# A change to a kernel

A Trainium2 kernel in Tile for eight cores. Each change is traced through the code before it is run; then its result is given, and at the end why.

## The inputs

The reference program's inputs, by name, type and shape, before any split over the cores:

~~~text
x: bfloat16 [32, 512, 64]
adj: bfloat16 [512, 512]
L0_gnn_weight_self: bfloat16 [64, 64]
L0_gnn_weight_neighbor: bfloat16 [64, 64]
L0_gnn_bias: bfloat16 [64]
L1_gnn_net_params: bfloat16 [8192]
L2_gnn_W: bfloat16 [64, 64]
L2_gnn_a: bfloat16 [128]
L3_gnn_Wh: bfloat16 [8, 64, 128]
L3_gnn_bh: bfloat16 [8, 128]
L3_gnn_W_out: bfloat16 [1024, 64]
L3_gnn_b_out: bfloat16 [64]
~~~

## The kernel

This version passes the check below. Lines that stand in the diff are not repeated here, as marked.

~~~python
from concourse import mybir, bass
from concourse.masks import make_identity
F32 = mybir.dt.float32
BF = mybir.dt.bfloat16
F16 = mybir.dt.float16
AF = mybir.ActivationFunctionType
ALU = mybir.AluOpType
AX = mybir.AxisListType
P = 128
T = 4
N = 512
F = 64
H = 8
D = 128
NB = 4
BIG2 = -9000000000000000.0
BIG3 = -1e16
def input_shard_spec():
    return {"x": (("core_a", "core_b", "hbm"), None, None)}
def kernel(tc, ins, outs):
    nc = tc.nc
    V, S, G, PE = nc.vector, nc.scalar, nc.gpsimd, nc.tensor
    out = outs[0]
    with (
        tc.sbuf_pool(name="const", bufs=1) as cp,
# ... lines 26 to 207 stand in the diff
            V.tensor_tensor(dst, po[:, :, 0:F], r[:].unsqueeze(2).to_broadcast([P, T, F]), ALU.mult)
        def adj_mul(h):
            pa = ps_a.tile([P, N], F32, name="pa")
            for j in range(T):
                PE.matmul(pa[:], h[:, j, :], adjT[:, j, :], start=(j == 0), stop=(j == T - 1))
# ... lines 213 to 218 stand in the diff
            hT = wp.tile([P, N], F16, name="hT")
            transpose_pair(h2d, hT, idh, F16)
# ... lines 221 to 227 stand in the diff
                PE.matmul(o, ts[:, t * P:(t + 1) * P], bWn[:].rearrange("p b f -> p (b f)"), start=False, stop=False)
# ... lines 229 to 400 stand in the diff
~~~

## The check

Each version is built for the chip and then run in the instruction-level simulator with its race detector on. The run must end, and the outputs must be finite and agree with the reference within bounds. A version can fail by a data race, a semaphore race, a deadlock, NaN or inf, wrong values, a read of memory that it has not written, or a refusal by the build. The simulator fills memory that was never written with NaN and refuses most reads of bytes that still belong to an earlier tile. Tile gives a tile its slot at its first write; tiles of one tag take their slots in the order in which the code first writes them, while other ready work may be reordered; a deadlock over slots is found when the kernel is built. The race detector takes semaphore waits and drains, with what follows from them, as order. Queue order serves between TensorE's matmuls and transposes, except in the row-tile case below; on another engine it does not order a compute instruction's write after an earlier compute instruction's read, whatever the distance. It also counts as data races, when nothing orders them, two engines on one PSUM bank and 32-partition quadrant, reads included; two matmuls from different row tiles of one tiling mode into one bank and quadrant; and two Pool instructions in which different Q7 cores both read or both write the same 16 partitions, the cores being counted from each operand's start partition. A wait on an engine's compute instruction covers its earlier compute instructions. Most reads of SBUF or PSUM bytes last written under another tensor's name are refused, padding included.

## Change 1, to the kernel above

~~~diff
--- before.py
+++ after.py
@@ -26,182 +26,161 @@
         tc.sbuf_pool(name="state", bufs=1) as sp,
         tc.sbuf_pool(name="work", bufs=2) as wp,
         tc.sbuf_pool(name="small", bufs=4) as mp,
-        tc.psum_pool(name="ps_s", bufs=3) as ps_s,
-        tc.psum_pool(name="ps_t", bufs=2) as ps_t,
+        tc.psum_pool(name="ps_s", bufs=5) as ps_s,
         tc.psum_pool(name="ps_a", bufs=2) as ps_a,
         tc.psum_pool(name="ps_o", bufs=1) as ps_o,
     ):
         S.preload_act_table_set("natural_log_exp_and_others")
-        adjn = cp.tile([P, T, N], BF, name="adjn")
+        adjn = wp.tile([P, T, N], BF, name="pts", bufs=3)
         nc.sync.dma_start(out=adjn[:], in_=ins["adj"][:, :].rearrange("(p t) m -> p t m", t=T))
         xin = cp.tile([P, NB, T, F], BF, name="xin")
-        nc.scalar.dma_start(out=xin[:], in_=ins["x"][:, :, :].rearrange("b (p t) f -> p b t f", t=T))
-        Wn = cp.tile([P, F], BF, name="Wn")
-        Ws = cp.tile([P, F], BF, name="Ws")
-        W1 = cp.tile([P, 2, F], BF, name="W1")
+        nc.gpsimd.dma_start(out=xin[:], in_=ins["x"][:, :, :].rearrange("b (p t) f -> p b t f", t=T))
+        bWs = cp.tile([P, 2, F], BF, name="bWs")
+        bWn = cp.tile([P, 2, F], BF, name="bWn")
+        bW1 = cp.tile([P, 2, 2, F], BF, name="bW1")
+        V.memset(bWs[:], 0.0)
+        V.memset(bWn[:], 0.0)
+        V.memset(bW1[:], 0.0)
         npv = ins["L1_gnn_net_params"][:].rearrange("(l f g) -> f l g", l=2, f=F)
-        W2 = cp.tile([F, 2, F], BF, name="W2")
         WhP = cp.tile([P, H // 2, D], BF, name="WhP")
         wv = ins["L3_gnn_Wh"][:, :, :].rearrange("(i two) c d -> two c i d", two=2)
-        for h in range(2):
-            sl = slice(h * F, (h + 1) * F)
-            nc.sync.dma_start(out=Wn[sl, :], in_=ins["L0_gnn_weight_neighbor"][:, :])
-            nc.sync.dma_start(out=Ws[sl, :], in_=ins["L0_gnn_weight_self"][:, :])
-            nc.sync.dma_start(out=W1[sl, :, :], in_=npv)
-            nc.sync.dma_start(out=WhP[sl, :, :], in_=wv[h])
-            nc.scalar.dma_start(out=W2[:, h, :], in_=ins["L2_gnn_W"][:, :])
         b0 = cp.tile([1, 2, F], BF, name="b0")
         b0v = ins["L0_gnn_bias"][:].rearrange("(o f) -> o f", o=1)
         for h in range(2):
-            nc.scalar.dma_start(out=b0[:, h, :], in_=b0v)
+            sl = slice(h * F, (h + 1) * F)
+            nc.sync.dma_start(out=bWs[sl, h, :], in_=ins["L0_gnn_weight_self"][:, :])
+            nc.sync.dma_start(out=bWn[sl, h, :], in_=ins["L0_gnn_weight_neighbor"][:, :])
+            nc.sync.dma_start(out=b0[:, h, :], in_=b0v)
+        for h in range(2):
+            nc.sync.dma_start(out=bW1[h * F:(h + 1) * F, :, h, :], in_=npv)
+        W2 = cp.tile([F, F], BF, name="W2")
+        nc.sync.dma_start(out=W2[:], in_=ins["L2_gnn_W"][:, :])
         a2 = cp.tile([F, 2], BF, name="a2")
         with nc.allow_non_contiguous_dma("small"):
-            nc.scalar.dma_start(out=a2[:], in_=ins["L2_gnn_a"][:].rearrange("(k f) -> f k", k=2))
+            nc.sync.dma_start(out=a2[:], in_=ins["L2_gnn_a"][:].rearrange("(k f) -> f k", k=2))
+        for h in range(2):
+            nc.sync.dma_start(out=WhP[h * F:(h + 1) * F, :, :], in_=wv[h])
         bhn = cp.tile([H, D], BF, name="bhn")
-        nc.scalar.dma_start(out=bhn[:], in_=ins["L3_gnn_bh"][:, :])
+        nc.sync.dma_start(out=bhn[:], in_=ins["L3_gnn_bh"][:, :])
         Wout = cp.tile([P, H, F], BF, name="Wout")
-        nc.scalar.dma_start(out=Wout[:], in_=ins["L3_gnn_W_out"][:, :].rearrange("(h d) f -> d h f", h=H))
+        nc.sync.dma_start(out=Wout[:], in_=ins["L3_gnn_W_out"][:, :].rearrange("(h d) f -> d h f", h=H))
         bout = cp.tile([P, F], BF, name="bout")
-        nc.scalar.dma_start(out=bout[:], in_=ins["L3_gnn_b_out"][:].rearrange("(o f) -> o f", o=1).to_broadcast([P, F]))
+        nc.sync.dma_start(out=bout[:], in_=ins["L3_gnn_b_out"][:].rearrange("(o f) -> o f", o=1).to_broadcast([P, F]))
         idf = cp.tile([P, P], F32, name="idf")
         make_identity(nc, idf[:])
         idb = cp.tile([P, P], BF, name="idb")
         V.tensor_copy(idb[:], idf[:])
         idh = cp.tile([P, P], F16, name="idh")
         V.tensor_copy(idh[:], idf[:])
-        nid = cp.tile([P, P], BF, name="nid")
-        V.tensor_scalar(nid[:], idf[:], BIG3, None, ALU.mult)
         ones = cp.tile([1, P], BF, name="ones")
         V.memset(ones[:], 1.0)
         eps = cp.tile([P, 1], F32, name="eps")
         V.memset(eps[:], 1e-5)
-        def blockdiag(name, src, cols=F):
-            t = cp.tile([P, 2, cols], BF, name=name)
-            G.memset(t[:], 0.0)
-            G.tensor_copy(t[0:F, 0, :], src[0:F, :])
-            G.tensor_copy(t[F:P, 1, :], src[F:P, :])
-            return t
-        bWn = blockdiag("bWn", Wn)
-        bWs = blockdiag("bWs", Ws)
-        bW1 = [blockdiag("bW1%d" % i, W1[:, i, :]) for i in range(2)]
-        adjp = cp.tile([P, T, N], BF, name="adjp")
-        for t in range(T):
-            V.tensor_copy(adjp[:, t, :].rearrange("p (j q) -> p j q", j=T),
-                          adjn[:, t, :].rearrange("p (q j) -> p j q", j=T))
+        adjv = adjn[:].rearrange("p t (q j) -> p t j q", j=T)
         adjT = cp.tile([P, T, N], BF, name="adjT")
         for j in range(T):
-            pt = ps_t.tile([P, 2 * N], BF, name="pt")
-            for t in range(T):
-                PE.transpose(pt[:, t * P:(t + 1) * P], adjp[:, t, j * P:(j + 1) * P], idb[:])
+            pt = ps_s.tile([P, 2 * N], BF, name="pq")
+            for t in range(T):
+                PE.transpose(pt[:, t * P:(t + 1) * P], adjv[:, t, j, :], idb[:])
             if j % 2:
                 V.tensor_copy(adjT[:, j, :], pt[:, 0:N])
             else:
                 S.copy(adjT[:, j, :], pt[:, 0:N])
-        mask3 = cp.tile([P, T, N], F16, name="mask3")
-        V.tensor_scalar(mask3[:], adjp[:], 0.0, None, ALU.is_equal)
+        adjp = cp.tile([P, T, N], BF, name="adjp")
+        mask3 = wp.tile([P, T, N], F16, name="p", bufs=3)
         mask3b = cp.tile([P, T, N], BF, name="mask3b")
-        V.tensor_copy(mask3b[:], mask3[:])
         adjm = cp.tile([P, T, N], BF, name="adjm")
-        V.tensor_tensor(adjm[:], adjp[:], mask3b[:], ALU.add)
         mb2 = cp.tile([P, T, N], BF, name="mb2")
-        V.tensor_scalar(mb2[:], adjp[:], 0.0, BIG2, ALU.is_le, ALU.mult)
+        nid = cp.tile([P, P], BF, name="nid")
         W2T = cp.tile([P, 2, F], BF, name="W2T")
-        G.memset(W2T[:], 0.0)
-        pt = ps_t.tile([P, 2 * N], BF, name="pt")
-        PE.transpose(pt[:, 0:F], W2[:].rearrange("o k f -> o (k f)"), idb[0:F, 0:F])
-        V.tensor_copy(W2T[0:F, 0, :], pt[0:F, 0:F])
-        V.tensor_copy(W2T[F:P, 1, :], pt[F:P, 0:F])
-        pa = ps_a.tile([P, N], F32, name="pa")
-        PE.matmul(pa[:, 0:2], W2[:].rearrange("o k f -> o (k f)"), a2[:], start=True, stop=True)
         wa1 = cp.tile([P, 2], F16, name="wa1")
-        V.memset(wa1[:], 0.0)
-        V.tensor_copy(wa1[0:F, 0:1], pa[0:F, 0:1])
-        V.tensor_copy(wa1[F:P, 1:2], pa[F:P, 0:1])
-        wa2c = cp.tile([P, 1], F32, name="wa2c")
-        V.tensor_copy(wa2c[:], pa[:, 1:2])
         wa2 = cp.tile([P, P], F16, name="wa2")
-        V.tensor_copy(wa2[:], wa2c[:].to_broadcast([P, P]))
         bhT = cp.tile([P, H], F32, name="bhT")
-        pt = ps_t.tile([P, 2 * N], BF, name="pt")
-        PE.transpose(pt[:, 0:H], bhn[:], idb[0:H, 0:H])
-        V.tensor_scalar(bhT[:], pt[:, 0:H], 0.99, None, ALU.mult)
-        bhb = cp.tile([P, H], BF, name="bhb")
-        V.tensor_copy(bhb[:], pt[:, 0:H])
         crow = cp.tile([1, F], BF, name="crow")
-        pa = ps_a.tile([P, N], F32, name="pa")
-        for h in range(H):
-            PE.matmul(pa[0:1, 0:F], bhb[:, h:h + 1], Wout[:, h, :], start=(h == 0), stop=(h == H - 1))
-        V.tensor_scalar(crow[:], pa[0:1, 0:F], 0.01, None, ALU.mult)
         M = cp.tile([P, H // 2, F], BF, name="M")
         A = cp.tile([F, H // 2, P], BF, name="A")
-        for i in range(H // 2):
-            pt = ps_t.tile([P, 2 * N], BF, name="pt")
-            PE.transpose(pt[:, 0:P], WhP[:, i, :], idb[:])
-            wt = wp.tile([P, P], BF, name="wt")
-            V.tensor_copy(wt[:], pt[:, 0:P])
-            pa = ps_a.tile([P, N], F32, name="pa")
-            for h in range(2):
-                sl = slice(h * F, (h + 1) * F)
-                PE.matmul(pa[0:F, sl], wt[:, sl], wt[:, sl], start=True, stop=True)
-            V.tensor_copy(A[:, i, :], pa[0:F, 0:P])
-            pa = ps_a.tile([P, N], F32, name="pa")
-            for h in range(2):
-                sl = slice(h * F, (h + 1) * F)
-                PE.matmul(pa[sl, 0:F], wt[:, sl], Wout[:, 2 * i + h, :], start=True, stop=True)
-            V.tensor_scalar(M[:, i, :], pa[:, 0:F], 0.01, None, ALU.mult)
         rhs = [[cp.tile([P, 8, N], F16, name="rhs%d%d" % (k, e)) for e in range(2)] for k in range(2)]
         Z = [[cp.tile([P, N], BF, name="z%d%d" % (k, e)) for e in range(2)] for k in range(2)]
-        for k in range(2):
-            for e in range(2):
-                dst = slice(F, P) if e == 0 else slice(0, F)
-                rv = rhs[k][e][dst, :, :].rearrange("p (t o) n -> p t o n", o=2)
-                for o in range(2):
-                    nc.sync.dma_start(out=rv[:, :, o, :], in_=mask3[o * F:(o + 1) * F, :, :])
-                lo = F if e == 0 else 0
-                V.tensor_copy(Z[k][e][dst, :].rearrange("p (k n) -> p k n", n=F),
-                              nid[dst, lo:lo + F].unsqueeze(1).to_broadcast([F, 8, F]))
+        def setup_l2():
+            for t in range(T):
+                V.tensor_copy(adjp[:, t, :].rearrange("p (j q) -> p j q", j=T), adjv[:, t])
+            V.tensor_scalar(mb2[:], adjp[:], 0.0, BIG2, ALU.is_le, ALU.mult)
+            G.memset(W2T[:], 0.0)
+            G.memset(wa1[:], 0.0)
+            W2d = wp.tile([F, 2, F], BF, name="W2d", bufs=1)
+            G.tensor_copy(W2d[:], W2[:].unsqueeze(1).to_broadcast([F, 2, F]))
+            pt = ps_s.tile([P, 2 * N], BF, name="pq")
+            PE.transpose(pt[:, 0:F], W2d[:].rearrange("o k f -> o (k f)"), idb[0:F, 0:F])
+            S.copy(W2T[0:F, 0, :], pt[0:F, 0:F])
+            S.copy(W2T[F:P, 1, :], pt[F:P, 0:F])
+            pa = ps_s.tile([P, N], F32, name="pq")
+            PE.matmul(pa[:, 0:2], W2d[:].rearrange("o k f -> o (k f)"), a2[:], start=True, stop=True)
+            S.copy(wa1[0:F, 0:1], pa[0:F, 0:1])
+            S.copy(wa1[F:P, 1:2], pa[F:P, 0:1])
+            wa2c = mp.tile([P, 1], F32, name="wa2c", bufs=1)
+            S.copy(wa2c[:], pa[:, 1:2])
+            G.tensor_copy(wa2[:], wa2c[:].to_broadcast([P, P]))
+        def setup_l3():
+            V.tensor_scalar(mask3[:], adjp[:], 0.0, None, ALU.is_equal)
+            V.tensor_scalar(nid[:], idf[:], BIG3, None, ALU.mult)
+            for k in range(2):
+                for e in range(2):
+                    dst = slice(F, P) if e == 0 else slice(0, F)
+                    rv = rhs[k][e][dst, :, :].rearrange("p (t o) n -> p t o n", o=2)
+                    for o in range(2):
+                        nc.sync.dma_start(out=rv[:, :, o, :], in_=mask3[o * F:(o + 1) * F, :, :])
+                    lo = F if e == 0 else 0
+                    V.tensor_copy(Z[k][e][dst, :].rearrange("p (k n) -> p k n", n=F),
+                                  nid[dst, lo:lo + F].unsqueeze(1).to_broadcast([F, 8, F]))
+            V.tensor_scalar(mask3b[:], adjp[:], 0.0, None, ALU.is_equal)
+            V.tensor_tensor(adjm[:], adjp[:], mask3b[:], ALU.add)
+            pt = ps_s.tile([P, 2 * N], BF, name="pq")
+            PE.transpose(pt[:, 0:H], bhn[:], idb[0:H, 0:H])
+            bhb = mp.tile([P, H], BF, name="bhb", bufs=1)
+            V.tensor_copy(bhb[:], pt[:, 0:H])
+            V.tensor_scalar(bhT[:], pt[:, 0:H], 0.99, None, ALU.mult)
+            pa = ps_s.tile([P, N], F32, name="pq")
+            for h in range(H):
+                PE.matmul(pa[0:1, 0:F], bhb[:, h:h + 1], Wout[:, h, :], start=(h == 0), stop=(h == H - 1))
+            V.tensor_scalar(crow[:], pa[0:1, 0:F], 0.01, None, ALU.mult)
+            pt = ps_s.tile([P, 2 * N], BF, name="pq")
+            for i in range(H // 2):
+                PE.transpose(pt[:, i * P:(i + 1) * P], WhP[:, i, :], idb[:])
+            wt = wp.tile([P, N], BF, name="wt", bufs=1)
+            V.tensor_copy(wt[:], pt[:, 0:N])
+            pa = ps_s.tile([P, N], F32, name="pq")
+            pm = ps_s.tile([P, N], F32, name="pq")
+            for h in range(H):
+                w = wt[:, h * F:(h + 1) * F]
+                PE.matmul(pa[0:F, h * F:(h + 1) * F], w, w, start=True, stop=True)
+                PE.matmul(pm[(h % 2) * F:(h % 2 + 1) * F, (h // 2) * F:(h // 2 + 1) * F], w, Wout[:, h, :], start=True, stop=True)
+            V.tensor_copy(A[:].rearrange("c i d -> c (i d)"), pa[0:F, :])
+            V.tensor_scalar(M[:].rearrange("p i f -> p (i f)"), pm[:, 0:H // 2 * F], 0.01, None, ALU.mult)
         def layernorm(xv, hv, nb):
             g = nb * T
-            s = mp.tile([P, g], F32, name="ln_s")
-            V.tensor_reduce(s[:].rearrange("p (b t) -> p b t", t=T), xv, axis=AX.X, op=ALU.add)
-            nm = mp.tile([P, g], F32, name="ln_m")
-            V.tensor_scalar(nm[:], s[:], -1.0 / F, None, ALU.mult)
-            c = wp.tile([P, g, F], F32, name="ln_c")
-            cv = c[:].rearrange("p (b t) f -> p b t f", t=T)
-            V.tensor_tensor(cv, xv, nm[:].rearrange("p (b t) -> p b t", t=T).unsqueeze(3).to_broadcast([P, nb, T, F]), ALU.add)
-            sq = wp.tile([P, g, F], F32, name="ln_q")
-            S.activation(sq[:], c[:], AF.Square)
-            v = mp.tile([P, g], F32, name="ln_v")
-            V.tensor_reduce(v[:], sq[:], axis=AX.X, op=ALU.add)
+            st = mp.tile([P, g, 6], F32, name="ln_s")
+            mv = mp.tile([P, nb, T, 2], F32, name="ln_m")
+            for b in range(nb):
+                for t in range(T):
+                    V.bn_stats(st[:, b * T + t, :], xv[:, b, t, :])
+            for b in range(nb):
+                for t in range(T):
+                    V.bn_aggr(mv[:, b, t, :], st[:, b * T + t, :])
             lv = mp.tile([P, g], F32, name="ln_l")
-            S.activation(lv[:], v[:], AF.Ln, bias=eps[:], scale=1.0 / F)
+            S.activation(lv[:].rearrange("p (b t) -> p b t", t=T), mv[:, :, :, 1], AF.Ln, bias=eps[:])
             r = mp.tile([P, g], F32, name="ln_r")
             S.activation(r[:], lv[:], AF.Exp, scale=-0.5)
+            c = wp.tile([P, g, F], F32, name="ln_c")
+            V.tensor_tensor(c[:].rearrange("p (b t) f -> p b t f", t=T), xv,
+                            mv[:, :, :, 0:1].to_broadcast([P, nb, T, F]), ALU.subtract)
             for b in range(nb):
                 V.scalar_tensor_tensor(hv[:, b], c[:, b * T:(b + 1) * T, :], 0.0,
                                        r[:, b * T:(b + 1) * T].unsqueeze(2).to_broadcast([P, T, F]), ALU.max, ALU.mult)
         def transpose_pair(src, dst, idn, dt):
-            pt = ps_t.tile([P, 2 * N], dt, name="pt")
+            pt = ps_a.tile([P, 2 * N], dt, name="pa")
             for t in range(T):
                 PE.transpose(pt[:, t * P:(t + 1) * P], src[:, t, :], idn[:])
             V.tensor_copy(dst[:], pt[:, 0:N])
-        def attend(p, rv):
-            pts = wp.tile([P, T, T, P], F16, name="pts", bufs=2)
-            for u in range(2):
-                pt = ps_t.tile([P, 2 * N], F16, name="pt")
-                for t in range(2):
-                    for j in range(T):
-                        PE.transpose(pt[:, (t * T + j) * P:(t * T + j + 1) * P], p[:, 2 * u + t, j * P:(j + 1) * P], idh[:])
-                dv = pts[:, 2 * u:2 * u + 2, :, :].rearrange("p t j n -> p (t j n)")
-                if u:
-                    S.copy(dv, pt[:])
-                else:
-                    V.tensor_copy(dv, pt[:])
-            po = ps_o.tile([P, T, F + 1], F32, name="po")
-            for t in range(T):
-                for j in range(T):
-                    PE.matmul(po[:, t, :], pts[:, t, j, :], rv[:, j, :], start=(j == 0), stop=(j == T - 1))
-            return po
         def normalise(po, dst):
             r = mp.tile([P, T], F32, name="rec")
             V.reciprocal(r[:], po[:, :, F])
@@ -213,6 +192,7 @@
             return pa
         def prologue(k):
             xv = xin[:, 2 * k:2 * k + 2]
+            yield
             h = wp.tile([P, T, 2, F], F16, name="h")
             layernorm(xv, h[:].rearrange("p t b f -> p b t f"), 2)
             h2d = h[:].rearrange("p t b f -> p t (b f)")
@@ -221,7 +201,7 @@
             pa = adj_mul(h2d)
             ts = wp.tile([P, N], F16, name="ts")
             S.copy(ts[:], pa[:])
-            po = ps_a.tile([P, T, 2, F], F32, name="pa")
+            po = ps_s.tile([P, T, 2, F], F32, name="pq")
             for t in range(T):
                 o = po[:, t].rearrange("p b f -> p (b f)")
                 PE.matmul(o, hT[:, t * P:(t + 1) * P], bWs[:].rearrange("p b f -> p (b f)"), start=True, stop=False)
@@ -229,172 +209,307 @@
                 PE.matmul(o, ones[:], b0[:].rearrange("p b f -> p (b f)"), start=False, stop=True)
             x1 = sp.tile([P, 2, T, F], F32, name="x1_%d" % k)
             V.tensor_tensor(x1[:], xv, po[:].rearrange("p t b f -> p b t f"), ALU.add)
+            yield
             h = wp.tile([P, T, 2, F], F16, name="h")
             layernorm(x1[:], h[:].rearrange("p t b f -> p b t f"), 2)
             pa = adj_mul(h[:].rearrange("p t b f -> p t (b f)"))
             ts = wp.tile([P, N], F16, name="ts")
             S.copy(ts[:], pa[:])
-            po = ps_a.tile([P, T, 2, F], F32, name="pa")
+            po = ps_s.tile([P, T, 2, F], F32, name="pq")
             for t in range(T):
                 PE.matmul(po[:, t].rearrange("p b f -> p (b f)"), ts[:, t * P:(t + 1) * P],
-                          bW1[0][:].rearrange("p b f -> p (b f)"), start=True, stop=True)
+                          bW1[:, 0].rearrange("p b f -> p (b f)"), start=True, stop=True)
+            yield
             z = wp.tile([P, T, P], BF, name="z")
             S.activation(z[:], po[:].rearrange("p t b f -> p t (b f)"), AF.Relu)
             pa = adj_mul(z)
             tz = wp.tile([P, N], BF, name="tz")
             S.copy(tz[:], pa[:])
-            po = ps_a.tile([P, T, 2, F], F32, name="pa")
+            po = ps_s.tile([P, T, 2, F], F32, name="pq")
             for t in range(T):
                 PE.matmul(po[:, t].rearrange("p b f -> p (b f)"), tz[:, t * P:(t + 1) * P],
-                          bW1[1][:].rearrange("p b f -> p (b f)"), start=True, stop=True)
+                          bW1[:, 1].rearrange("p b f -> p (b f)"), start=True, stop=True)
             x2 = sp.tile([P, 2, T, F], F32, name="x2_%d" % k)
             for b in range(2):
                 V.scalar_tensor_tensor(x2[:, b], po[:, :, b, :], 0.0, x1[:, b], ALU.max, ALU.add)
+            yield
             h = wp.tile([P, T, 2, F], F16, name="h")
             layernorm(x2[:], h[:].rearrange("p t b f -> p b t f"), 2)
             hT = wp.tile([P, N], F16, name="hT")
             transpose_pair(h[:].rearrange("p t b f -> p t (b f)"), hT, idh, F16)
-            po = ps_a.tile([P, T, 2, F], F32, name="pa")
+            po = ps_s.tile([P, T, 2, F], F32, name="pq")
             for t in range(T):
                 PE.matmul(po[:, t].rearrange("p b f -> p (b f)"), hT[:, t * P:(t + 1) * P],
                           W2T[:].rearrange("p b f -> p (b f)"), start=True, stop=True)
             wh = wp.tile([P, 2, T, F + 1], F16, name="wh")
             G.memset(wh[:, :, :, F:F + 1], 1.0)
             S.copy(wh[:, :, :, 0:F].rearrange("p b t f -> p t b f"), po[:])
-            pe1 = ps_a.tile([P, T, 2], F32, name="pa")
+            pe1 = ps_s.tile([P, T, 2], F32, name="pq")
             for t in range(T):
                 PE.matmul(pe1[:, t, :], hT[:, t * P:(t + 1) * P], wa1[:], start=True, stop=True)
             e1 = mp.tile([P, 2, T], F32, name="e1")
             V.tensor_copy(e1[:].rearrange("p b t -> p t b"), pe1[:])
             x3 = sp.tile([P, 2, T, F], F32, name="x3_%d" % k)
-            for b in range(2):
-                sl = slice(b * F, (b + 1) * F)
-                pb = ps_a.tile([P, N], F32, name="pa")
-                PE.matmul(pb[:], wa2[sl, :], hT[sl, :], start=True, stop=True)
-                mx = mp.tile([P, T], F32, name="mx2")
-                lg = [wp.tile([P, N], F32, name="sc", bufs=10) for t in range(T)]
-                for t in range(T):
-                    V.tensor_tensor_reduce(lg[t][:], pb[:], mb2[:, t, :], 1.0, -3.0e38, ALU.add, ALU.max, mx[:, t:t + 1])
+            st[k] = (x2, hT, wh, e1, x3)
+            yield
+        tasks = {}
+        def add(slot, fn, prio=3):
+            tasks.setdefault(slot, []).append((prio, fn))
+        taken = set()
+        def add_back(u, g, rv, done):
+            while taken & {g, g + 1, g + 2}:
+                g += 1
+            taken.update((g, g + 1, g + 2))
+            def av(ts):
+                if 0 in ts:
+                    u.po = ps_o.tile([P, T, F + 1], F32, name="po")
+                for t in ts:
+                    for j in range(T):
+                        PE.matmul(u.po[:, t, :], u.pts[:, t * T + j, :], rv()[:, j, :], start=(j == 0), stop=(j == T - 1))
+            add(g, lambda: av((0, 1)))
+            add(g + 1, lambda: av((2,)))
+            add(g + 2, lambda: (av((3,)), done()))
+            return g
+        def add_transpose(u, g, dma):
+            if dma:
+                def go():
+                    u.pts = wp.tile([P, T * T, P], F16, name="pts", bufs=3)
+                    nc.sync.dma_start_transpose(out=u.pts[:], in_=u.p[:].rearrange("p t m -> p (t m)"))
+                add(g, go, 2)
+                return g + 6
+            def half(v):
+                if v == 0:
+                    u.pts = wp.tile([P, T * T, P], F16, name="pts", bufs=3)
+                pt = ps_s.tile([P, 2 * N], F16, name="pq")
+                for c in range(8):
+                    t, j = 2 * v + c // T, c % T
+                    PE.transpose(pt[:, c * P:(c + 1) * P], u.p[:, t, j * P:(j + 1) * P], idh[:])
+                dv = u.pts[:, 8 * v:8 * v + 8, :].rearrange("p c n -> p (c n)")
+                if v:
+                    S.copy(dv, pt[:])
+                else:
+                    V.tensor_copy(dv, pt[:])
+            add(g, lambda: half(0))
+            add(g + 2, lambda: half(1))
+            return g + 3
+        class Obj:
+            pass
+        def soft(u, t):
+            if t == 0:
+                u.p = wp.tile([P, T, N], F16, name="p", bufs=3)
+            pq = u.pq[t]
+            mx = mp.tile([P, 1], F32, name="mx", bufs=8)
+            V.tensor_tensor_reduce(pq[:], pq[:], adjm[:, t, :], 1.0, -3.0e38, ALU.mult, ALU.max, mx[:])
+            nm = mp.tile([P, 1], F32, name="nm", bufs=8)
+            G.tensor_scalar(nm[:], mx[:], -1.0, None, ALU.mult)
+            S.activation(u.p[:, t, :], pq[:], AF.Exp, bias=nm[:])
+        LEAD = 2
+        def l2_unit(b, g, dma):
+            u = Obj()
+            x2, hT, wh, e1, x3 = st[b // 2]
+            e1 = e1[:, b % 2]
+            x2, x3, wh = x2[:, b % 2], x3[:, b % 2], wh[:, b % 2]
+            def pre():
+                sl = slice((b % 2) * F, (b % 2 + 1) * F)
+                u.pb = ps_a.tile([P, N], F32, name="pa")
+                PE.matmul(u.pb[:], wa2[sl, :], hT[sl, :], start=True, stop=True)
+                u.lg = [wp.tile([P, N], F32, name="lg", bufs=7) for t in range(T)]
+                u.mx = mp.tile([P, T], F32, name="mx2")
+            def mid():
                 m1 = mp.tile([P, T], F32, name="m1")
-                V.tensor_tensor(m1[:], mx[:], e1[:, b], ALU.add)
+                V.tensor_tensor(m1[:], u.mx[:], e1, ALU.add)
                 m2 = mp.tile([P, T], F32, name="m2")
                 V.scalar_tensor_tensor(m2[:], m1[:], 0.2, m1[:], ALU.mult, ALU.max)
-                nm = mp.tile([P, T], F32, name="nm2")
-                V.tensor_scalar(nm[:], m2[:], -1.0, None, ALU.mult)
-                c1 = mp.tile([P, T], F32, name="c1")
-                V.tensor_tensor(c1[:], e1[:, b], nm[:], ALU.add)
-                c2 = mp.tile([P, T], F32, name="c2")
-                V.scalar_tensor_tensor(c2[:], e1[:, b], 0.2, nm[:], ALU.mult, ALU.add)
-                p = wp.tile([P, T, N], F16, name="p")
-                pb2 = wp.tile([P, T, N], F16, name="p2", bufs=1)
-                for t in range(T):
-                    S.activation(p[:, t, :], lg[t][:], AF.Exp, bias=c1[:, t:t + 1])
-                    S.activation(pb2[:, t, :], lg[t][:], AF.Exp, bias=c2[:, t:t + 1], scale=0.2)
-                    V.tensor_tensor(p[:, t, :], p[:, t, :], pb2[:, t, :], ALU.max)
-                o = attend(p, wh[:, b])
+                u.c1 = mp.tile([P, T], F32, name="c1")
+                V.tensor_tensor(u.c1[:], e1, m2[:], ALU.subtract)
+                u.c2 = mp.tile([P, T], F32, name="c2")
+                V.scalar_tensor_tensor(u.c2[:], e1, 0.2, m2[:], ALU.mult, ALU.subtract)
+                u.p = wp.tile([P, T, N], F16, name="p", bufs=3)
+            def ex(t):
+                p2 = wp.tile([P, N], F16, name="p2")
+                S.activation(u.p[:, t, :], u.lg[t][:], AF.Exp, bias=u.c1[:, t:t + 1])
+                S.activation(p2[:], u.lg[t][:], AF.Exp, bias=u.c2[:, t:t + 1], scale=0.2)
+                V.tensor_tensor(u.p[:, t, :], u.p[:, t, :], p2[:], ALU.max)
+            def done():
                 hp = wp.tile([P, T, F], F32, name="hp")
-                normalise(o, hp[:])
+                normalise(u.po, hp[:])
                 mn = wp.tile([P, T, F], F32, name="mn")
-                G.tensor_scalar(mn[:], hp[:], 0.0, None, ALU.min)
+                V.tensor_scalar(mn[:], hp[:], 0.0, None, ALU.min)
                 S.activation(mn[:], mn[:], AF.Exp)
-                V.scalar_tensor_tensor(x3[:, b], hp[:], 0.0, x2[:, b], ALU.max, ALU.add)
-                V.scalar_tensor_tensor(x3[:, b], mn[:], -1.0, x3[:, b], ALU.add, ALU.add)
-            return x3
-        def softmax_rows(ps_tiles, p):
-            mx = mp.tile([P, T], F32, name="mx")
-            sc = [wp.tile([P, N], F32, name="sc", bufs=10) for t in range(T)]
-            for t in range(T):
-                V.tensor_tensor_reduce(sc[t][:], ps_tiles(t)[:], adjm[:, t, :], 1.0, -3.0e38, ALU.mult, ALU.max, mx[:, t:t + 1])
-            nm = mp.tile([P, T], F32, name="nm")
-            G.tensor_scalar(nm[:], mx[:], -1.0, None, ALU.mult)
-            for t in range(T):
-                S.activation(p[:, t, :], sc[t][:], AF.Exp, bias=nm[:, t:t + 1])
-        def layer3(bi, x3):
-            k = bi % 2
-            h = wp.tile([P, T, F + 1], F16, name="h3")
-            G.memset(h[:, :, F:F + 1], 1.0)
-            layernorm(x3.unsqueeze(1), h[:, :, 0:F].unsqueeze(1), 1)
-            hh = wp.tile([P, T, 2, F], F16, name="hh")
-            G.tensor_copy(hh[:], h[:, :, 0:F].unsqueeze(2).to_broadcast([P, T, 2, F]))
-            hT = wp.tile([P, N], F16, name="hT3")
-            transpose_pair(hh[:].rearrange("p t b f -> p t (b f)"), hT, idh, F16)
-            R = rhs[k]
-            for e in range(2):
-                sl = slice(e * F, (e + 1) * F)
-                nc.sync.dma_start(out=R[e][sl, :, :], in_=hT[sl, :].unsqueeze(1).to_broadcast([F, 8, N]))
-            cat = wp.tile([P, H, N], BF, name="cat")
-            oTs = [wp.tile([P, N], F16, name="oT", bufs=8) for i in range(H // 2)]
-            for i in range(H // 2):
+                V.scalar_tensor_tensor(x3, hp[:], 0.0, x2, ALU.max, ALU.add)
+                V.scalar_tensor_tensor(x3, mn[:], -1.0, x3, ALU.add, ALU.add)
+            add(g - LEAD, pre, 0)
+            for t in range(T):
+                add(g + t, lambda t=t: V.tensor_tensor_reduce(u.lg[t][:], u.pb[:], mb2[:, t, :], 1.0, -3.0e38, ALU.add, ALU.max, u.mx[:, t:t + 1]), 1)
+                add(g + T + t, lambda t=t: ex(t), 1)
+            add(g + T - 1, mid, 2)
+            add_back(u, add_transpose(u, g + 2 * T - 1, dma), lambda: wh, done)
+        Bs = {}
+        def l3_start(bi, g):
+            B = Bs[bi] = Obj()
+            B.x3 = st[bi // 2][4][:, bi % 2]
+            B.R = rhs[bi % 2]
+            def s0():
+                B.h = wp.tile([P, T, F + 1], F16, name="h3", bufs=3)
+                G.memset(B.h[:, :, F:F + 1], 1.0)
+                layernorm(B.x3.unsqueeze(1), B.h[:, :, 0:F].unsqueeze(1), 1)
+                B.hh = wp.tile([P, T, 2, F], F16, name="hh")
+                G.tensor_copy(B.hh[:], B.h[:, :, 0:F].unsqueeze(2).to_broadcast([P, T, 2, F]))
+            def s1():
+                B.hT = wp.tile([P, N], F16, name="hT3")
+                transpose_pair(B.hh[:].rearrange("p t b f -> p t (b f)"), B.hT, idh, F16)
+                for e in range(2):
+                    sl = slice(e * F, (e + 1) * F)
+                    nc.sync.dma_start(out=B.R[e][sl, :, :], in_=B.hT[sl, :].unsqueeze(1).to_broadcast([F, 8, N]))
+                B.cat = wp.tile([P, H, N], BF, name="cat")
+                B.oT = [wp.tile([P, N], F16, name="oT", bufs=8) for i in range(H // 2)]
+                B.on = {}
+            add(g, s0)
+            add(g + 3, s1)
+        def l3_q(bi, i, g):
+            B = Bs[bi]
+            def go():
                 zz = Z[i % 2]
                 pa = ps_a.tile([P, N], F32, name="pa")
-                PE.matmul(pa[:], A[:, i, :], hT[0:F, :], start=True, stop=True)
-                S.copy(zz[0][0:F, :], pa[0:F, :])
-                V.tensor_copy(zz[1][F:P, :], pa[F:P, :])
-                on = wp.tile([P, T, 2, F], F16, name="on")
-                for e in range(2):
-                    def scores(t, e=e):
-                        pq = ps_s.tile([P, N], F32, name="pq")
-                        for o in range(2):
-                            blk = 2 * t + o
-                            PE.matmul(pq[o * F:(o + 1) * F, :], zz[e][:, blk * F:(blk + 1) * F], R[e][:, blk, :], start=True, stop=True)
-                        return pq
-                    p = wp.tile([P, T, N], F16, name="p")
-                    softmax_rows(scores, p)
-                    po = attend(p, h)
-                    normalise(po, on[:, :, e, :])
-                oT = oTs[i]
-                transpose_pair(on[:].rearrange("p t b f -> p t (b f)"), oT, idh, F16)
-                for e in range(2):
-                    sl = slice(e * F, (e + 1) * F)
-                    pa = ps_a.tile([P, N], F32, name="pa")
-                    PE.matmul(pa[:], WhP[sl, i, :], oT[sl, :], start=True, stop=True)
-                    hd = 2 * i + e
-                    S.activation(cat[:, hd, :], pa[:], AF.Relu, bias=bhT[:, hd:hd + 1], scale=0.99)
-            ph = ps_a.tile([P, T, F], F32, name="pa")
-            for t in range(T):
+                PE.matmul(pa[:], A[:, i, :], B.hT[0:F, :], start=True, stop=True)
+                zs = wp.tile([P, N], BF, name="zs")
+                S.copy(zs[:], pa[:])
+                G.tensor_copy(zz[0][0:F, :], zs[0:F, :])
+                G.tensor_copy(zz[1][F:P, :], zs[F:P, :])
+            add(g, go)
+        def head_unit(bi, hd, g, dma):
+            B = Bs[bi]
+            u = Obj()
+            u.pq = {}
+            i, e = hd // 2, hd % 2
+            def scores(t):
+                zz = Z[i % 2][e]
+                pq = u.pq[t] = ps_s.tile([P, N], F32, name="pq")
+                for o in range(2):
+                    blk = 2 * t + o
+                    PE.matmul(pq[o * F:(o + 1) * F, :], zz[:, blk * F:(blk + 1) * F], B.R[e][:, blk, :], start=True, stop=True)
+            def done():
+                if e == 0:
+                    B.on[i] = wp.tile([P, T, 2, F], F16, name="on")
+                normalise(u.po, B.on[i][:, :, e, :])
+            def ot():
+                transpose_pair(B.on[i][:].rearrange("p t b f -> p t (b f)"), B.oT[i], idh, F16)
+            def wh(k):
+                sl = slice(k * F, (k + 1) * F)
+                pa = ps_a.tile([P, N], F32, name="pa")
+                PE.matmul(pa[:], WhP[sl, i, :], B.oT[i][sl, :], start=True, stop=True)
+                S.activation(B.cat[:, 2 * i + k, :], pa[:], AF.Relu, bias=bhT[:, 2 * i + k:2 * i + k + 1], scale=0.99)
+            if e == 0:
+                l3_q(bi, i, g - 7)
+            for t in range(T):
+                add(g + t - LEAD, lambda t=t: scores(t), 0)
+                add(g + t, lambda t=t: soft(u, t), 1)
+            gb = add_transpose(u, g + T - 1, dma)
+            gb = add_back(u, gb, lambda: B.h, done)
+            if e == 1:
+                add(gb + 4, ot)
+                add(gb + 6, lambda: wh(0))
+                add(gb + 7, lambda: wh(1))
+            return gb + 8
+        def out_pre(bi, g):
+            B = Bs[bi]
+            def h2(t):
+                if t == 0:
+                    B.ph = ps_a.tile([P, T, F], F32, name="pa")
                 tl = slice(t * P, (t + 1) * P)
-                PE.matmul(ph[:, t, :], ones[:], crow[:], start=True, stop=False)
+                PE.matmul(B.ph[:, t, :], ones[:], crow[:], start=True, stop=False)
                 for i in range(H // 2):
-                    PE.matmul(ph[:, t, :], oTs[i][:, tl], M[:, i, :], start=False, stop=False)
+                    PE.matmul(B.ph[:, t, :], B.oT[i][:, tl], M[:, i, :], start=False, stop=False)
                 for hd in range(H):
-                    PE.matmul(ph[:, t, :], cat[:, hd, tl], Wout[:, hd, :], start=False, stop=(hd == H - 1))
-            hl = wp.tile([P, T, 3, F], BF, name="hl")
-            V.tensor_copy(hl[:, :, 0, :], ph[:])
-            V.tensor_tensor(hl[:, :, 1, :], ph[:], hl[:, :, 0, :], ALU.subtract)
-            G.tensor_copy(hl[:, :, 2, :], hl[:, :, 0, :])
-            hv = wp.tile([P, T, F + 1], BF, name="hv")
-            G.memset(hv[:, :, F:F + 1], 1.0)
-            G.tensor_copy(hv[:, :, 0:F], hl[:, :, 0, :])
-            t1 = wp.tile([P, N], BF, name="t1")
-            transpose_pair(hl[:, :, 0:2, :].rearrange("p t b f -> p t (b f)"), t1, idb, BF)
-            t2 = wp.tile([P, N], BF, name="t2")
-            transpose_pair(hl[:, :, 1:3, :].rearrange("p t b f -> p t (b f)"), t2, idb, BF)
-            def scores2(t):
-                pq = ps_s.tile([P, N], F32, name="pq")
+                    PE.matmul(B.ph[:, t, :], B.cat[:, hd, tl], Wout[:, hd, :], start=False, stop=(hd == H - 1))
+            def split():
+                hl = B.hl = wp.tile([P, T, 3, F], BF, name="hl")
+                B.hv = wp.tile([P, T, F + 1], BF, name="hv")
+                G.memset(B.hv[:, :, F:F + 1], 1.0)
+                V.tensor_copy(hl[:, :, 0, :], B.ph[:])
+                V.tensor_tensor(hl[:, :, 1, :], B.ph[:], hl[:, :, 0, :], ALU.subtract)
+                G.tensor_copy(hl[:, :, 2, :], hl[:, :, 0, :])
+                G.tensor_copy(B.hv[:, :, 0:F], hl[:, :, 0, :])
+            def tr(k):
+                x = wp.tile([P, N], BF, name="t%d" % k)
+                transpose_pair(B.hl[:, :, k:k + 2, :].rearrange("p t b f -> p t (b f)"), x, idb, BF)
+                if k == 0:
+                    B.t1 = x
+                else:
+                    B.t2 = x
+            for t in range(T):
+                add(g + t, lambda t=t: h2(t))
+            add(g + T, split)
+            add(g + T + 1, lambda: tr(0))
+            add(g + T + 2, lambda: tr(1))
+            return g + T + 3
+        def out_unit(bi, g, dma, ob):
+            B = Bs[bi]
+            u = Obj()
+            u.pq = {}
+            def scores(t):
+                pq = u.pq[t] = ps_s.tile([P, N], F32, name="pq")
                 tl = slice(t * P, (t + 1) * P)
                 PE.matmul(pq[:], nid[:], mask3b[:, t, :], start=True, stop=False)
-                PE.matmul(pq[:], t1[0:F, tl], t1[0:F, :], start=False, stop=False)
-                PE.matmul(pq[:], t1[:, tl], t2[:], start=False, stop=True)
-                return pq
-            p = wp.tile([P, T, N], F16, name="p")
-            softmax_rows(scores2, p)
-            po = attend(p, hv)
-            y = wp.tile([P, T, F], F32, name="y")
-            normalise(po, y[:])
-            V.tensor_tensor(y[:], y[:], bout[:].unsqueeze(1).to_broadcast([P, T, F]), ALU.add)
-            yl = wp.tile([P, T, F], F32, name="yl")
-            V.scalar_tensor_tensor(yl[:], y[:], 0.01, y[:], ALU.mult, ALU.max)
-            ob = wp.tile([P, T * F], BF, name="ob")
-            V.tensor_tensor(ob[:].rearrange("p (t f) -> p t f", t=T), yl[:], x3, ALU.add)
-            return ob
-        ov = out[:, :, :].rearrange("(r b) (p t) f -> b p r (t f)", b=NB, t=T)
-        for k in range(2):
-            x3 = prologue(k)
-            for b in range(2):
-                ob = layer3(2 * k + b, x3[:, b])
-                ev = wp.tile([P, 8, T * F], BF, name="ev")
-                with tc.collective(replica_groups=[list(range(8))], shared_outs=[ev[:]], sems=1) as cc:
-                    (recv,) = cc.sems
-                    inc = cc.remote_dma_broadcast_einops(ev[:], ob[:], remote_sem=recv, repeat="R p f -> S p R f")
-                    cc.wait_inc(recv, 16, acquire=[ev[:]])
-                nc.sync.dma_start(out=ov[2 * k + b], in_=ev[:])
+                PE.matmul(pq[:], B.t1[0:F, tl], B.t1[0:F, :], start=False, stop=False)
+                PE.matmul(pq[:], B.t1[:, tl], B.t2[:], start=False, stop=True)
+            def done():
+                y = wp.tile([P, T, F], F32, name="y")
+                normalise(u.po, y[:])
+                V.tensor_tensor(y[:], y[:], bout[:].unsqueeze(1).to_broadcast([P, T, F]), ALU.add)
+                yl = wp.tile([P, T, F], F32, name="yl")
+                V.scalar_tensor_tensor(yl[:], y[:], 0.01, y[:], ALU.mult, ALU.max)
+                V.tensor_tensor(ob.rearrange("p (t f) -> p t f", t=T), yl[:], B.x3, ALU.add)
+            for t in range(T):
+                add(g + t - LEAD, lambda t=t: scores(t), 0)
+                add(g + t, lambda t=t: soft(u, t), 1)
+            gb = add_transpose(u, g + T - 1, dma)
+            gb = add_back(u, gb, lambda: B.hv, done)
+            return gb + 3
+        st = {}
+        pros = [prologue(0), prologue(1)]
+        for stage in range(5):
+            for pr in pros:
+                next(pr)
+            if stage == 1:
+                setup_l2()
+            if stage == 2:
+                setup_l3()
+        obs = [sp.tile([P, NB - 1, T * F], BF, name="ob0"), sp.tile([P, 1, T * F], BF, name="ob1")]
+        evs = [sp.tile([P, 8, NB - 1, T * F], BF, name="ev0"), sp.tile([P, 8, 1, T * F], BF, name="ev1")]
+        ov = out[:, :, :].rearrange("(r b) (p t) f -> p r b (t f)", b=NB, t=T)
+        g = LEAD
+        for b in range(NB):
+            l2_unit(b, g, True)
+            g += T
+        l3_start(0, LEAD + 17)
+        g = LEAD + 17 + 12
+        ready = {}
+        for b in range(NB):
+            dma = b < NB - 1
+            for hd in range(H):
+                if b > 0 and hd == 6:
+                    assert ready[b - 1] <= g - LEAD, (ready, g)
+                    out_unit(b - 1, g, True, obs[0][:, b - 1, :])
+                    g += T
+                if hd == 3 and b < NB - 1:
+                    l3_start(b + 1, g)
+                last = head_unit(b, hd, g, dma)
+                g += T
+            ready[b] = out_pre(b, last)
+        g = ready[NB - 1] + LEAD
+        out_unit(NB - 1, g, False, obs[1][:, 0, :])
+        ET = mybir.EngineType
+        with tc.manual_schedule(engines={ET.PE, ET.DVE, ET.Activation, ET.Pool}):
+            for slot in sorted(tasks):
+                for _, fn in sorted(tasks[slot], key=lambda z: z[0]):
+                    fn()
+        for k, (b0_, nb) in enumerate(((0, NB - 1), (NB - 1, 1))):
+            ev = evs[k]
+            with tc.collective(replica_groups=[list(range(8))], shared_outs=[ev[:]], sems=1) as cc:
+                (recv,) = cc.sems
+                cc.remote_dma_broadcast_einops(ev[:].rearrange("p r b f -> p r (b f)"), obs[k][:].rearrange("p b f -> p (b f)"),
+                                               remote_sem=recv, repeat="R p f -> S p R f")
+                cc.wait_inc(recv, 16, acquire=[ev[:]])
+            for b in range(nb):
+                nc.sync.dma_start(out=ov[:, :, b0_ + b, :], in_=ev[:, :, b, :])
~~~

### Trace

1. Hunks in the diff's order.
 - Pools: `ps_t` goes, `ps_s` becomes 5.
 - Constants: `adjn` moves to tag `pts`, `xin` loads from the Pool queue, block-diagonal weights are filled by V memset plus DMA, `adjT` comes from the strided `adjv`, and `mask3` moves to tag `p`.
 - Setup: `setup_l2` and `setup_l3` use `pq` tiles.
 - `layernorm`: `bn_stats` and `bn_aggr`.
 - Prologues: generators, interleaved, with `po` in `ps_s`.
 - Layers 2, 3 and output: slot tasks under `manual_schedule`. The softmax of layer 3 and the output writes in place in PSUM, and `pts` is filled by DMA transpose, except in batch 3's heads and the last output unit, which use PE transposes.
 - End: two collectives with `obs` and `evs`.

2. PSUM. Banks are 5 + 2 + 1 = 8. The largest tiles, `[P, 2*N]` at two bytes and `[P, N]` F32, are 2048 B; `po` is 4·65·4 = 1040 B. Eight of eight fit.

3. SBUF, bytes per partition.
 - Const: small weights and identities 7232, five 4096 masks 20480, `nid` to `A` 2496, `rhs` 32768, `Z` 4096. Sum 67072.
 - State: six x tiles 12288, `obs` 2048, `evs` 16384. Sum 30720.
 - Work: `pts` and `p` 24576, `W2d` and `wt` 1280, `ln_c` 4096, five 2048 pairs (`h`, `hT`, `ts`, `z`, `tz`) 10240, `wh` 2112, `lg` 14336, `p2`/`hp`/`mn` 6144, `h3` 1632, `hh` and `hT3` 4096, `cat` 16384, `oT` 8192, `zs` and `on` 4096, `hl` 3072, `hv` 1088, `t0` and `t1` 4096, `y` and `yl` 4096. Sum 109536.
 - Small: about 2752.
 - Total 210080 against about 208 KiB. About 2.7 KB remain, a tight fit, with any hidden scratch not counted.

4. Setup values. `adjv` is `p t j q`, so `adjv[:, t, j, :]` equals the old `adjp[:, t, j*P:...]`, read with step 4; `adjT` is unchanged. `adjp` is copied from `adjv[:, t]` in `setup_l2`, before `mb2`, `mask3` and `adjm`. Old blocks of `A` were `pa[0:F, sl]` per pair; now `pa[0:F, h*F:...]` with i = h//2, the same layout. `pm[(h%2)*F, (h//2)*F]` matches `M`. Each matmul there has start and stop set, so a bank-wide clear loses no partial sum. `bWs`, `bWn` and `bW1` are wholly zeroed and then partly loaded: no unwritten byte.

5. Is `adjn` still needed when the tag `pts` is reused? Its last reader is the `adjp` copy in `setup_l2`; there are three slots, and the release depends on all readers. `mask3` in tag `p` is read by the `rhs` DMAs only; the l2 `p` tiles take other slots or wait for those DMAs. No cycle: the DMAs need only `mask3`.

6. Generators. Five yields, five `next` calls each. At stage 1 two `hT` tiles exist and finish; at stage 4 two more take the two slots and stay for the l2 units. `wh` likewise has two. At stage 2 both `po` tiles stay live in `ps_s` while `setup_l3` needs at most two at once (`pa`, `pm`): 4 of 5. Their reader, `S.activation(z[:], ...)`, depends on no later `pq`.

7. Layernorm. `bn_stats` gives six values per 64-element row, `bn_aggr` mean and variance. `mv[..., 1]` feeds Ln with `eps`, previously sum of squares over F: equal. `[P, nb, T, 2]` is fully written before its reads.

8. l2 slots. Units at g = 2, 6, 10, 14. `pb` is made at 0, 4, 8, 12 and last read at 5, 9, 13, 17: at most 2 live in `ps_a`, and the next user is `s1` at 22. `lg` has at most 5 live of 7. `mid` at g+3 has prio 2, after the prio 1 reduce. DMA transposes fall at 9, 13, 17, 21 and the back parts at 15–17, 19–21, 23–25, 27–29. At 17 three `pts` live, of three. `c1` is e1 − m2 and `c2` is 0.2·e1 − m2, as before.

9. l3 slots. `l3_start(0, 19)` runs `s0` at 19, after `done` at 17; `s1` at 22. Head 0 has g = 31, `l3_q` at 24, scores 29–32, soft 31–34, transpose 34, back 40–42. Head 1 goes back at 44–46, `ot` at 48, `wh` at 50 and 51. `l3_q` for i = 2 at 40 rewrites `Z[0]`, whose last scores are at 36. `pq` has three live per slot; a `half` adds one.

10. Batch borders. For b = 0 head 7 has g = 59, gb = 68, last 76, ready 83; the assertion at hd 6 of b = 1 compares with 87 − 2 = 85: holds. b = 1: ready 119, against 121. b = 2: ready 155, against 157. `rhs[0]` is rewritten for batch 2 at slot 78, after batch 0's scores end near 60. `ph` holds one `pa` bank for five slots; other users evacuate within their own slot in the second.

11. The switch to PE transposes at b = 3: raw back is g+6, while the preceding DMA unit occupies g+5 to g+7. `taken` moves it to g+8, the next to delta 7, then 6. `pts` live: the ones written at g−1, g+3 and g+7 at slot g+7, three of three, with the one from g−5 finished at g+3. Around the DMA `out_unit` at hd 6 the count again peaks at three. `po` uses three-slot intervals that `taken` keeps disjoint, so its single bank suffices and the even head's `done` precedes the odd one's.

12. In-place softmax: `V.tensor_tensor_reduce(pq[:], pq[:], adjm...)` writes F32 to PSUM with one PSUM input, legal on VectorE by the Trainium skill's PSUM page. The Exp on ScalarE waits on it and on `nm`. PE writes the bank again only after that release.

13. Pool: `zs` is evacuated by S to SBUF, so Pool touches no PSUM. Do the `[F:P]` copies conflict with full-width Pool operations on other cores? They touch other bytes, and the base kernel's `G.tensor_copy(t[F:P, 1, :], ...)` followed by the next full `G.memset` is the same pair of write patterns in a version that passes. The two halves themselves touch disjoint partitions. The `W2T` memset is ordered before the S copies by a tile dependency.

14. DMA transposes all issue from `nc.sync`, one stream, so the skill's corruption between streams does not arise. Block c = t·T + j of `u.pts` matches `rv()[:, j, :]`. The final units use PE. `ov[:, :, b, :]` and `ev[:, :, b, :]` are both `[P, 8, T*F]`, and batch index r·NB + b is preserved; each collective has its own semaphore and buffer.

15. Weighing. No fault follows from the printed lines. The riskiest new access is the `pts` slot reuse under fixed engine orders, closed by `taken` and the count of three. The remaining doubts are the 2.7 KB of space margin and builder details of `manual_schedule`. Forecast: it passes.

Verdict before the run: it passes the check (chance of passing: 75 in 100).

### Result

The version passed the check.

## Why change 1 passed

A near version deadlocked:

~~~text
concourse.bass_interp.DeadlockException: Deadlock detected!
Tile po_2913 (needed by I-2914, InstMatmult from kernel.py::264) is waiting for a slot of tag 'po' (without tag= or offset=, a tile's tag is its name) of pool 'ps_o' (bufs=1); all of that tag's slots are held by po_2882.
If the tiles on a line above must be live at the same time, raise bufs= for their tag or give some of them another tag.
Core 0, ins I-2915, InstMatmult from kernel.py::264 deadlocked waiting for instruction I-2914, InstMatmult from kernel.py::264 to start in instruction I-2915
[cut]
~~~

From that version to this one:

~~~diff
--- before.py
+++ after.py
@@ -256,5 +256,9 @@
         def add(slot, fn, prio=3):
             tasks.setdefault(slot, []).append((prio, fn))
+        taken = set()
         def add_back(u, g, rv, done):
+            while taken & {g, g + 1, g + 2}:
+                g += 1
+            taken.update((g, g + 1, g + 2))
             def av(ts):
                 if 0 in ts:
@@ -266,4 +270,5 @@
             add(g + 1, lambda: av((2,)))
             add(g + 2, lambda: (av((3,)), done()))
+            return g
         def add_transpose(u, g, dma):
             if dma:
@@ -401,5 +406,5 @@
                 add(g + t, lambda t=t: soft(u, t), 1)
             gb = add_transpose(u, g + T - 1, dma)
-            add_back(u, gb, lambda: B.h, done)
+            gb = add_back(u, gb, lambda: B.h, done)
             if e == 1:
                 add(gb + 4, ot)
@@ -460,5 +465,5 @@
                 add(g + t, lambda t=t: soft(u, t), 1)
             gb = add_transpose(u, g + T - 1, dma)
-            add_back(u, gb, lambda: B.hv, done)
+            gb = add_back(u, gb, lambda: B.hv, done)
             return gb + 3
         st = {}
~~~

The easiest place to break is the one bank of `ps_o` when batch 3 turns from DMA to PE transposes. A head or output unit on the DMA path has its raw back start at g + 9, one on the PE path at g + 6.

Batch 2's head 7 has g = 131, so its back part takes slots 140 to 142. Batch 3's head 0 has g = 135, raw start 141. Unshifted, slot 141 would issue head 0's `av((0, 1))`, which first writes a new `po`, before head 7's `av((3,))` and `done()` at 142. The list for PE is fixed by `tc.manual_schedule`, so the new matmul would wait for a slot that only work behind it in the same list can free.

`while taken & {g, g + 1, g + 2}:` moves head 0 to 143. The batch 2 output unit inside batch 3 makes the same collision: g = 159 gives 168 to 170, and head 6 (g = 163) has raw start 169, moved to 171.

The near version lacks exactly this loop and the `return g` that passes its result on, and its message says `po_2913` waits while `po_2882` holds tag `po`, bufs=1. The message does not name units; by the slots, head 7 and head 0 are the first pair to overlap, since the back parts before them take three slots and start at least four apart. The rule, that one slot needs disjoint first-write-to-last-read intervals in a fixed order, comes from the code and the message.

The trace in hindsight. The forecast was right. Step 11 decided it: it found the overlap of g+5 to g+7 with raw g+6, moved the start to g+8, and ended on `po` intervals that `taken` keeps disjoint. The near run confirms that this loop is load-bearing. Step 15 ranks `pts` first, while the near version broke on `po`.

The first reason of step 13, other bytes, does not answer the check, which counts partitions; what supports that step is the base kernel's pair that passes. The sums recount: 210080 bytes, about 2700 spare; ready at 83, 119 and 155 against 85, 121 and 157; at most three `pts`.

The doubts of step 15 are settled for the build and simulator: the space margin holds and `manual_schedule` accepts the order. Behaviour on a chip is not run.

To carry over. When units under a fixed engine order share a one-slot tag and their latency changes midway, lay out first write and last read by slot across the change, and check that the intervals do not overlap.
